# A change to a kernel

A Trainium2 kernel in raw Bass. Each change is traced through the code before it is run; then its result is given, and at the end why.

## The inputs

From the reference program:

~~~python
kernel_name = 'mk_seq_postln_d1_jaxref_r8_e687d2'
_drawn_inputs = setup_inputs
def setup_inputs(seed: int=0):
    np.random.seed(seed)
    _w = jnp.asarray
    def _L0_attn_setup():
        import jax, jax.numpy as jnp
        import numpy as np
        DIM = 128
        HEADS = 16
        HEAD_DIM = DIM // HEADS
        FEAT = 32
        B, N = (4, 512)
        def _elu1(x):
            return jnp.where(x > 0, x + 1.0, jnp.exp(x))
        key = jax.random.key(seed)
        k_x, k_qkv, k_proj, k_wo, k_bo = jax.random.split(key, 5)
        x = jax.random.normal(k_x, (B, N, DIM), dtype=jnp.float32)
        w_qkv = jax.random.normal(k_qkv, (DIM, 3 * DIM), dtype=jnp.float32) * (1.0 / np.sqrt(DIM))
        proj_matrix = jax.random.normal(k_proj, (HEADS, HEAD_DIM, FEAT), dtype=jnp.float32) * (1.0 / np.sqrt(HEAD_DIM))
        w_out = jax.random.normal(k_wo, (DIM, DIM), dtype=jnp.float32) * (1.0 / np.sqrt(DIM))
        b_out = jax.random.normal(k_bo, (DIM,), dtype=jnp.float32) * 0.01
        return {'x': x, 'w_qkv': w_qkv, 'proj_matrix': proj_matrix, 'w_out': w_out, 'b_out': b_out}
    _L0_attn_in = _L0_attn_setup()
    def _L0_ffn_setup():
        import jax, jax.numpy as jnp
        import numpy as np
        B, S, H, F, E = (4, 256, 128, 512, 8)
        key = jax.random.key(seed)
        ks = jax.random.split(key, 8)
        s = 1.0 / np.sqrt(H)
        sf = 1.0 / np.sqrt(F)
        return {'x': jax.random.normal(ks[0], (B, S, H), jnp.float32), 'wr': jax.random.uniform(ks[1], (H, E), jnp.float32, -s, s), 'br': jax.random.uniform(ks[2], (E,), jnp.float32, -s, s), 'w1': jax.random.uniform(ks[3], (E, H, F), jnp.float32, -s, s), 'b1': jax.random.uniform(ks[4], (E, F), jnp.float32, -s, s), 'w2': jax.random.uniform(ks[5], (E, F, H), jnp.float32, -sf, sf), 'b2': jax.random.uniform(ks[6], (E, H), jnp.float32, -sf, sf)}
    _L0_ffn_in = _L0_ffn_setup()
    _d = {'L0_attn_x': _L0_attn_in['x'], 'L0_attn_w_qkv': _L0_attn_in['w_qkv'], 'L0_attn_proj_matrix': _L0_attn_in['proj_matrix'], 'L0_attn_w_out': _L0_attn_in['w_out'], 'L0_attn_b_out': _L0_attn_in['b_out'], 'L0_ffn_wr': _L0_ffn_in['wr'], 'L0_ffn_br': _L0_ffn_in['br'], 'L0_ffn_w1': _L0_ffn_in['w1'], 'L0_ffn_b1': _L0_ffn_in['b1'], 'L0_ffn_w2': _L0_ffn_in['w2'], 'L0_ffn_b2': _L0_ffn_in['b2']}
    _x0 = _d['L0_attn_x']
    _d['L0_attn_x'] = jax.random.normal(jax.random.fold_in(jax.random.key(seed), 1), (4, 1024, 128), dtype=_x0.dtype)
    del _x0
    return _d
def setup_inputs(seed=0):
    import zlib
    import numpy as np
    out = dict(_drawn_inputs(seed))
    spreads = {}
    factors = {'L0_ffn_b1': 3.144}
    for name, (base, spread) in spreads.items():
        noise = np.random.default_rng([zlib.crc32(name.encode()), seed]).standard_normal(out[name].shape)
        drawn = base * np.exp(spread * noise) if base else spread * noise
        out[name] = jnp.asarray(drawn.astype(out[name].dtype))
    for name, factor in factors.items():
        out[name] = (out[name] * factor).astype(out[name].dtype)
    return out
~~~

## The kernel

This version passes the check below. Parts that the changes do not touch are left out, as marked.

~~~python
from contextlib import ExitStack
import concourse.bass as bass
from concourse import mybir
F32 = mybir.dt.float32
F32R = mybir.dt.float32r
BF16 = mybir.dt.bfloat16
I32 = mybir.dt.int32
U32 = mybir.dt.uint32
ALU = mybir.AluOpType
ACT = mybir.ActivationFunctionType
AX = mybir.AxisListType
ENG = mybir.EngineType
P = 128
LN_EPS = 1e-5
DEN_EPS = 1e-8
def build(nc, x, w_qkv, proj, w_out, b_out, wr, br, w1, b1, w2, b2, out):
    B, N, D = x.shape
    H, HD, F = proj.shape
    E, _, FF = w1.shape
    T = B * N // P
    TB = N // P
    GT = 4
    G = T // GT
    NF = H * F
    C = NF // P
    HC = H // C
    CD = HC * HD
    FC = FF // P
    NT = T + E - 1
    CAP = B * N + P
    RW = D + 4
    NO_TOKEN = 1 << 20
# ... lines 33 to 36 left out
    sorted_rows = nc.dram_tensor("sorted_rows", [E * CAP, RW], F32, kind="Internal").ap()
    ctx = ExitStack()
    with ctx:
        def sb(name, shape, dt=F32):
            return ctx.enter_context(nc.sbuf_tensor(name, shape, dt))
        def sem(name):
            return ctx.enter_context(nc.semaphore(name))
        pair = [ctx.enter_context(nc.psum_tensor(f"pair{i}", [P, 1024], F32)) for i in range(2)]
        bank = [pair[i // 2][:, (i % 2) * 512:(i % 2 + 1) * 512] for i in range(4)]
        bank += [ctx.enter_context(nc.psum_tensor(f"bank{i}", [P, 512], F32)) for i in range(4, 8)]
        ident = sb("ident", [P, P])
        before = sb("before", [P, P], BF16)
        ones_bf = sb("ones_bf", [P, P], BF16)
        head_mask = sb("head_mask", [P, H])
        wqkv_sb = sb("wqkv_sb", [P, 3 * D])
        proj_sb = sb("proj_sb", [P, F])
# ... lines 53 to 55 left out
        wkv_part = sb("wkv_part", [P, 2, NF + D], F32R)
        block_mask = sb("block_mask", [P, 2 * D])
        ones_kv = sb("ones_kv", [P, CD])
        den_eps = sb("den_eps", [P, 1])
        zero = sb("zero", [P, 1])
# ... lines 61 to 65 left out
        w1_part = sb("w1_part", [P, 2, E * FF], F32R)
        w2_sb = sb("w2_sb", [P, E * FF])
        b12_sb = sb("b12_sb", [P, E * (FF + D)])
        minus_half = sb("minus_half", [P, GT])
        expert_no = sb("expert_no", [P, E])
        region = sb("region", [P, E])
        xr = sb("xr", [P, 2, GT, D])
        xT_all = sb("xT_all", [P, 2, T * P], F32R)
        kfeat = sb("kfeat", [P, 2, NF])
        vals = sb("vals", [P, 2, D])
        kvT = sb("kvT", [P, 2 * D])
        kv_diag = sb("kv_diag", [P, B * 2 * D])
        QB = 3
        XR = 4
        xg = sb("xg", [P, 2, GT, D])
        qexp = sb("qexp", [P, QB, 512])
# ... lines 82 to 119 left out
        XS = 12
        NY = 4
# ... lines 122 to 145 left out
        x_turned = sem("x_turned")
        xT_high = sem("xT_high")
        xT_low = sem("xT_low")
        kv_pre = sem("kv_pre")
        k_exp = sem("k_exp")
        k_min = sem("k_min")
        k_done = sem("k_done")
        v_ready = sem("v_ready")
        kv_added = sem("kv_added")
        kvT_kept = sem("kvT_kept")
        kvT_turned = sem("kvT_turned")
        kv_kept = sem("kv_kept")
        xg_loaded = [sem("xg_loaded0"), sem("xg_loaded1")]
        xb_done = sem("xb_done")
        q_pre = sem("q_pre")
# ... lines 161 to 212 left out
        TAB_STEPS = 15
        def reach(eng, s, count):
            if not isinstance(count, int) or count > 0:
                eng.wait_ge(s, count)
        def offset(eng, kind, table, t, most):
            return nc.values_load(table[0:1, t:t + 1], engines=(kind,), min_val=0, max_val=most,
                                  skip_runtime_bounds_check_because="made on the chip from counts that add up")
        def product(out, weights, moving, spans, stop=True):
            for w, m in ((0, 0), (0, 1), (1, 0)):
                for to, of in spans:
                    last = nc.tensor.matmul(out[:, to], weights[:, w, :], moving[:, m, of], start=(w + m == 0), stop=(w == 1))
            return last
        LEAD1, LAG1 = 2, 3
        HALF = NF // 2
        kv_spans = [(slice(0, HALF), slice(0, HALF)), (slice(512, 512 + HALF + D), slice(HALF, NF + D))]
        keys = [pair[i][:, :].rearrange("p (a f) -> p a f", a=2)[:, :, 0:HALF] for i in range(2)]
        values = [pair[i][:, 512 + HALF:512 + HALF + D] for i in range(2)]
        xT_bank = [bank[4], bank[5]]
        kv_bank, kvT_bank = bank[6], bank[7]
        kexp = qexp[:, 0:2, :]
        hid, hT = qfeat[:, 0, 0:2, :], qfeat[:, 0, 2:4, :]
        q_bank = [bank[0], bank[1], bank[2]]
        num_bank, den_bank = bank[3], bank[4]
        o_bank, t2_bank, s_bank = bank[5], bank[6], bank[7]
        BY_RELU = (0, 2)
        xs_bank = [bank[0], bank[1]]
        h_bank = [bank[2], bank[3]]
        hT_bank = [bank[4], bank[5]]
        y_bank = [bank[6], bank[7]]
        PASS2 = range(0, G + 5)
        block = ctx.enter_context(nc.Block())
        @block.sync
        def _(sp):
            sp.dma_start(wqkv_sb[:, :], w_qkv).then_inc(const_in, 16)
            sp.dma_start(proj_sb[:, :], proj.rearrange("h d f -> (h d) f")).then_inc(const_in, 16)
            sp.dma_start(xr[:, 0, :, :], x_groups[0]).then_inc(x_loaded[0], 16)
            sp.dma_start(xr[:, 1, :, :], x_groups[1]).then_inc(x_loaded[1], 16)
            sp.dma_start(wout_sb[:, :], w_out).then_inc(const_in, 16)
            sp.dma_start(bout_sb[:, :], b_out.rearrange("(a d) -> a d", a=1).to_broadcast([P, D])).then_inc(const_in, 16)
            sp.dma_start(wr_sb[:, :], wr).then_inc(const_in, 16)
            sp.dma_start(br_sb[:, :], br.rearrange("(a d) -> a d", a=1).to_broadcast([P, E])).then_inc(const_in, 16)
            w1_rows = w1.rearrange("e h f -> (e h) f")
            for i in range(2, max(G, E + 2)):
                if i < G:
                    sp.wait_ge(x_turned, (i - 1) * GT)
                    sp.dma_start(xr[:, i % 2, :, :], x_groups[i]).then_inc(x_loaded[i % 2], 16)
                if i - 2 < E:
                    e = i - 2
                    reach(sp, w1_ready, e - 1)
                    sp.dma_start(w1_raw[:, e % 2, :], w1_rows[e * P:(e + 1) * P, :]).then_inc(w1_loaded[e % 2], 16)
            sp.dma_start(w2_sb[:, :].rearrange("p (e c h) -> p e c h", e=E, c=FC),
                         w2.rearrange("e (c p) h -> p e c h", p=P)).then_inc(ffn_in, 16)
            b12 = b12_sb[:, :].rearrange("p (e f) -> p e f", e=E)
            sp.dma_start(b12[:, :, 0:FF], b1.unsqueeze(0).to_broadcast([P, E, FF])).then_inc(ffn_in, 16)
            sp.dma_start(b12[:, :, FF:FF + D], b2.unsqueeze(0).to_broadcast([P, E, D])).then_inc(ffn_in, 16)
            for g in range(G):
                reach(sp, res_ready, g - 1)
                sp.dma_start(xg[:, g % 2, :, :], x_groups[g]).then_inc(xg_loaded[g % 2], 16)
            sp.wait_ge(tab_step, TAB_STEPS)
            sp.wait_ge(pool_consts, 1)
            for e in range(E):
                at = sp.value_load(pad_at[0:1, e:e + 1], min_val=0, max_val=E * CAP - P)
                sp.dma_start(sorted_rows[bass.ds(at, P), :], pad_rows[:, :]).then_inc(padded, 16)
            sp.wait_ge(padded, 16 * E)
            for i in range(XR):
                sp.wait_ge(scattered[i], 16 * GT * G // XR)
            for t in range(NT):
                reach(sp, xs_turned, t - XS + 1)
                if t >= XS:
                    sp.wait_ge(stored[t % NY], 16 * ((t - XS) // NY + 1))
                at = offset(sp, ENG.SP, row_tab, t, E * CAP - P)
                sp.dma_start(xs[:, t % XS, :], sorted_rows[bass.ds(at, P), :]).then_inc(xs_loaded[t % XS], 16)
        @block.gpsimd
        def _(pool):
# ... lines 287 to 326 left out
            def residual_base(g):
                par = g % 2
                if g == 0:
                    pool.wait_ge(const_in, 16 * 6)
                pool.wait_ge(xg_loaded[par], 16 * (g // 2 + 1))
                g_.tensor_tensor(xg[:, par, :, :], xg[:, par, :, :],
                                 bout_sb[:, :].unsqueeze(1).to_broadcast([P, GT, D]), ALU.add).then_inc(xb_done, 1)
            def inverse_deviation(g):
                par = g % 2
                pool.wait_ge(ve_ready, g + 1)
                reach(pool, x1_ready, g - 1)
                g_.tensor_tensor(rstd[:, par, :], var_eps[:, par, :], minus_half[:, :], ALU.pow).then_inc(rstd_ready, 1)
            def token_numbers(g):
                ring = g % XR
                if g >= XR:
                    pool.wait_ge(scattered[ring], 16 * GT * (g // XR))
                g_.iota(x1[:, ring, :, D:D + 1].bitcast(I32), pattern=[[P, GT], [0, 1]], base=g * GT * P,
                        channel_multiplier=1).then_inc(number_ready, 1)
            def scatter(g, tiles):
                ring = g % XR
                pool.wait_ge(dest_ready, g + 1)
                pool.wait_ge(x1_ready, g + 1)
                pool.wait_ge(number_ready, g + 1)
                for i in tiles:
                    g_.indirect_dma_start(out=sorted_rows, out_offset=bass.IndirectOffsetOnAxis(ap=dest[:, ring, i:i + 1], axis=0),
                                          in_=x1[:, ring, i, :], in_offset=None).then_inc(scattered[ring], 16)
            for s in PASS2:
                if 0 <= s - 2 < G:
                    token_numbers(s - 2)
                if 0 <= s - 4 < G:
                    scatter(s - 4, range(GT // 2))
                if 0 <= s - 2 < G:
                    inverse_deviation(s - 2)
                if 0 <= s - 4 < G:
                    scatter(s - 4, range(GT // 2, GT))
                if s < G:
                    residual_base(s)
            pool.wait_ge(tab_step, TAB_STEPS)
            pool.wait_ge(ffn_in, 16 * 3)
            last_token = pool.to_reg(B * N - 1)
            for s in range(1, NT + 2):
                if s - 1 < NT:
                    t = s - 1
                    pool.wait_ge(ve3_ready, t + 1)
# ... lines 371 to 381 left out
        def _(pe):
# ... lines 383 to 385 left out
            for i in range(2):
                nc.tensor.transpose(bank[0][:, i * P:(i + 1) * P], wqkv_sb[:, i * D:(i + 1) * D], ident[:, :]).then_inc(w_turned, 1)
            pe.wait_ge(w_turn_kept, 1)
            pe.wait_ge(proj_ready, 1)
            for i in (1, 0):
                mm(bank[1 + i][:, :], wT[:, i, :], proj_diag[:, :, :].rearrange("p h f -> p (h f)"),
                   start=True, stop=True).then_inc(w_feat_pre, 1)
            pe.wait_ge(w_high, 3)
            pe.wait_ge(w_low, 3)
            def turn(t):
                b = t // TB
                pe.wait_ge(x_loaded[(t // GT) % 2], 16 * (b + 1))
                reach(pe, xT_low, t - 1)
                nc.tensor.transpose(xT_bank[t % 2][:, 0:P], xr[:, (t // GT) % 2, t % GT, :], ident[:, :]).then_inc(x_turned, 1)
            def keys_values(t):
                pe.wait_ge(xT_high, t + 1)
                pe.wait_ge(xT_low, t + 1)
                reach(pe, k_done, t - 1)
                reach(pe, v_ready, t - 1)
                product(pair[t % 2], xT_all[:, :, t * P:(t + 1) * P], wkv_part, kv_spans).then_inc(kv_pre, 1)
            def add_kv(t):
                b = t // TB
                pe.wait_ge(k_done, t + 1)
                pe.wait_ge(v_ready, t + 1)
                if t % TB == 0:
                    reach(pe, kvT_kept, b)
                for a in range(2):
                    for k in range(C):
                        heads = slice(k * CD, (k + 1) * CD)
                        last = mm(kv_bank[heads, a * P:(a + 1) * P], ones_kv[:, :] if a else vals[:, t % 2, heads],
                                  kfeat[:, t % 2, k * P:(k + 1) * P],
                                  start=(t % TB == 0 and a == 0), stop=(t % TB == TB - 1), skip_group_check=True)
                last.then_inc(kv_added, 1)
            def turn_kv(b):
                pe.wait_ge(kvT_kept, b + 1)
                reach(pe, kv_kept, b)
                for a in range(2):
                    last = nc.tensor.transpose(kvT_bank[:, a * P:(a + 1) * P], kvT[:, a * P:(a + 1) * P], ident[:, :])
                last.then_inc(kvT_turned, 1)
            for s in range(-LEAD1, T + LAG1):
                if 0 <= s + 2 < T:
                    turn(s + 2)
                if 0 <= s + 1 < T:
                    keys_values(s + 1)
                if 0 <= s < T:
                    add_kv(s)
                if s >= 2 and (s - 2) % TB == TB - 1:
                    turn_kv((s - 2) // TB)
            def q_chunk(g, k):
                n = g * C + k
                reach(pe, q_done, n - QB + 1)
                product(q_bank[n % QB], wq_part[:, :, k * P:(k + 1) * P], xT_all[:, :, g * 512:(g + 1) * 512],
                        [(slice(0, 512), slice(0, 512))]).then_inc(q_pre, 1)
            def attend(g):
                b = g * GT // TB
                pe.wait_ge(q_done, C * (g + 1))
                pe.wait_ge(kv_kept, B)
                reach(pe, attnT_ready, g)
                for a in range(2):
                    for k in range(C):
                        heads = slice(k * CD, (k + 1) * CD)
                        at = (b * 2 + a) * D + k * CD
                        last = mm((den_bank, num_bank)[a == 0][heads, :], kv_diag[:, at:at + CD], qfeat[:, g % 2, k, :],
                                  start=True, stop=True, skip_group_check=True)
                last.then_inc(attn_pre, 1)
            def project(g):
                pe.wait_ge(attnT_ready, g + 1)
                reach(pe, res_ready, g)
                for i in range(GT):
                    last = mm(o_bank[:, i * P:(i + 1) * P], attnT[:, g % 2, i * P:(i + 1) * P], wout_sb[:, :],
                              start=True, stop=True)
                last.then_inc(out_pre, 1)
            def turn_x1(g):
                pe.wait_ge(x1_ready, g + 1)
                reach(pe, x1T_ready, g)
                for i in range(GT):
                    last = nc.tensor.transpose(t2_bank[:, i * P:(i + 1) * P], x1[:, g % XR, i, 0:D], ident[:, :])
                last.then_inc(x1_turned, 1)
            def scores(g):
                pe.wait_ge(x1T_ready, g + 1)
                reach(pe, next_ready, g)
                for i in range(GT):
                    last = mm(s_bank[:, i * E:(i + 1) * E], x1T[:, g % 2, i * P:(i + 1) * P], wr_sb[:, :],
                              start=True, stop=True)
                last.then_inc(score_pre, 1)
            def ranks(g):
                pe.wait_ge(onehot_ready, g + 1)
                slots = s_bank[:, 64:64 + (GT + 1) * E]
                mm(slots, before[:, :], onehot[:, :, :].rearrange("p i e -> p (i e)"), start=True, stop=False)
                for i in range(GT):
                    last = mm(s_bank[:, 64 + (i + 1) * E:64 + (GT + 1) * E], ones_bf[:, :],
                              onehot[:, i:i + 1, :].to_broadcast([P, GT - i, E]), start=False, stop=(i == GT - 1))
                last.then_inc(rank_pre, 1)
            for s in PASS2:
                if s < G:
                    q_chunk(s, 0)
                if 0 <= s - 4 < G:
                    ranks(s - 4)
                if 0 <= s - 3 < G:
                    turn_x1(s - 3)
                if 0 <= s - 2 < G:
                    project(s - 2)
                if 0 <= s - 1 < G:
                    attend(s - 1)
                if s < G:
                    q_chunk(s, 1)
                if 0 <= s - 3 < G:
                    scores(s - 3)
                if s < G:
                    q_chunk(s, 2)
                    q_chunk(s, 3)
            pe.wait_ge(tab_step, TAB_STEPS)
            pe.wait_ge(ffn_in, 16 * 3)
            pe.wait_ge(w1_ready, E)
            pe.wait_ge(w1_high, E)
            w_at = {}
            def weights_of(t):
                w_at[t] = offset(pe, ENG.PE, w_tab, t, (E - 1) * FF)
            def turn(t):
                pe.wait_ge(xs_loaded[t % XS], 16 * (t // XS + 1))
                reach(pe, xsT_low, t - 1)
                nc.tensor.transpose(xs_bank[t % 2][:, 0:P], xs[:, t % XS, 0:D], ident[:, :]).then_inc(xs_turned, 1)
            def up(t):
                pe.wait_ge(xsT_high, t + 1)
                pe.wait_ge(xsT_low, t + 1)
                reach(pe, hid_ready, t - 1)
                product(h_bank[t % 2], xsT[:, t % 2, :, :], w1_part, [(slice(0, FF), bass.ds(w_at[t], FF))]).then_inc(hid_pre, 1)
            def turn_hidden(t):
                pe.wait_ge(hid_ready, t + 1)
                reach(pe, hT_ready, t - 1)
                for k in range(FC):
                    last = nc.tensor.transpose(hT_bank[t % 2][:, k * P:(k + 1) * P], hid[:, t % 2, k * P:(k + 1) * P], ident[:, :])
                last.then_inc(hid_turned, 1)
            def down(t):
                pe.wait_ge(hT_ready, t + 1)
                reach(pe, yx_ready, t - 1)
                for k in range(FC):
                    last = mm(y_bank[t % 2][:, 0:D], hT[:, t % 2, k * P:(k + 1) * P], w2_sb[:, bass.ds(w_at[t] + k * D, D)],
                              start=(k == 0), stop=(k == FC - 1))
                last.then_inc(y_pre, 1)
            for s in range(-2, NT + 1):
                if s + 2 < NT:
# ... lines 528 to 537 left out
        def _(act):
            a_ = nc.scalar
            a_.preload_act_table_set("natural_log_exp_and_others")
            act.wait_ge(w_turned, 2)
            a_.copy(wT[:, :, :].rearrange("p a b -> p (a b)"), bank[0][:, 0:2 * P]).then_inc(w_turn_kept, 1)
            a_.copy(wkv_part[:, 0, NF:NF + D], wqkv_sb[:, 2 * D:3 * D]).then_inc(w_high, 1)
            for i in (1, 0):
                act.wait_ge(w_feat_pre, 2 - i)
                a_.copy((wq_part, wkv_part)[i][:, 0, 0:NF], bank[1 + i][:, :]).then_inc(w_high, 1)
            act.wait_ge(pool_consts, 1)
            def keep_xT(t):
                act.wait_ge(x_turned, t + 1)
                a_.copy(xT_all[:, 0, t * P:(t + 1) * P], xT_bank[t % 2][:, 0:P]).then_inc(xT_high, 1)
            def exp_keys(t):
                act.wait_ge(kv_pre, t + 1)
                reach(act, k_done, t - 1)
                a_.activation(kexp[:, t % 2, :].rearrange("p (a f) -> p a f", a=2), keys[t % 2], ACT.Exp).then_inc(k_exp, 1)
            def keep_values(t):
                reach(act, kv_added, t - 1)
                a_.copy(vals[:, t % 2, :], values[t % 2]).then_inc(v_ready, 1)
            def keep_kvT(b):
                act.wait_ge(kv_added, (b + 1) * TB)
                reach(act, kvT_turned, b)
                a_.copy(kvT[:, :], kv_bank[:, 0:2 * P]).then_inc(kvT_kept, 1)
            for s in range(-LEAD1, T + LAG1):
                if 0 <= s + 2 < T:
                    keep_xT(s + 2)
                if 0 <= s + 1 < T:
                    exp_keys(s + 1)
                    keep_values(s + 1)
                if 0 <= s < T and s % TB == TB - 1:
                    keep_kvT(s // TB)
            def exp_q(g, k):
                n = g * C + k
                act.wait_ge(q_pre, n + 1)
                reach(act, q_done, n - QB + 1)
                if k in BY_RELU:
                    a_.activation(qexp[:, n % QB, :], q_bank[n % QB][:, :], ACT.Relu, bias=zero[:, :], scale=-1.0).then_inc(q_neg, 1)
                    act.wait_ge(q_neg, g * len(BY_RELU) + BY_RELU.index(k) + 1)
                    a_.activation(qexp[:, n % QB, :], qexp[:, n % QB, :], ACT.Exp, bias=zero[:, :], scale=-1.0).then_inc(q_exp, 1)
                else:
                    a_.activation(qexp[:, n % QB, :], q_bank[n % QB][:, :], ACT.Exp).then_inc(q_exp, 1)
            def inverse(g):
                act.wait_ge(attn_pre, g + 1)
                reach(act, rden_ready, g - 1)
                a_.activation(den_inv[:, g % 2, :], den_bank[:, :], ACT.Ln, bias=den_eps[:, :]).then_inc(log_ready, 1)
                act.wait_ge(log_ready, g + 1)
                a_.activation(den_inv[:, g % 2, :], den_inv[:, g % 2, :], ACT.Exp, bias=zero[:, :], scale=-1.0).then_inc(inv_ready, 1)
            def layer_norm(g):
                par = g % 2
                act.wait_ge(shift_ready, g + 1)
                act.wait_ge(number_ready, g + 1)
                for i in range(GT):
                    last = a_.activation(x1[:, g % XR, i, 0:D], res[:, par, i, :], ACT.Identity,
                                         bias=shift[:, par, i:i + 1], scale=rstd[:, par, i:i + 1])
                last.then_inc(x1_ready, 1)
            def keep_x1T(g):
                act.wait_ge(x1_turned, g + 1)
                reach(act, score_pre, g - 1)
                a_.copy(x1T[:, g % 2, :], t2_bank[:, :]).then_inc(x1T_ready, 1)
            for s in PASS2:
                if s < G:
                    exp_q(s, 0)
                if 0 <= s - 3 < G:
                    keep_x1T(s - 3)
                if 0 <= s - 1 < G:
                    inverse(s - 1)
                if s < G:
                    exp_q(s, 1)
                    exp_q(s, 2)
                if 0 <= s - 2 < G:
                    layer_norm(s - 2)
                if s < G:
                    exp_q(s, 3)
            for s in range(-2, NT + 2):
                if s + 2 < NT:
                    t = s + 2
                    act.wait_ge(xs_turned, t + 1)
                    reach(act, hid_pre, t - 1)
                    a_.copy(xsT[:, t % 2, 0, :], xs_bank[t % 2][:, 0:P]).then_inc(xsT_high, 1)
                if 0 <= s < NT:
                    t = s
                    act.wait_ge(hid_turned, t + 1)
                    reach(act, y_pre, t - 1)
                    a_.activation(hT[:, t % 2, :], hT_bank[t % 2][:, :], ACT.Gelu).then_inc(hT_ready, 1)
                if s >= 2:
                    t = s - 2
                    act.wait_ge(shift3_ready, t + 1)
                    if t >= NY:
                        act.wait_ge(stored[t % NY], 16 * (t // NY))
                    a_.activation(y[:, t % NY, :], res3[:, t % 2, :], ACT.Identity, bias=shift3[:, t % 2, :],
                                  scale=rstd3[:, t % 2, :]).then_inc(y_ready, 1)
        @block.vector
        def _(dve):
# ... lines 632 to 639 left out
            for i in (1, 0):
                dve.wait_ge(w_high, 3 - i)
                part = (wq_part, wkv_part)[i]
                v.tensor_tensor(part[:, 1, 0:NF], bank[1 + i][:, :], part[:, 0, 0:NF].bitcast(F32), ALU.subtract).then_inc(w_low, 1)
            def low_part(t):
                dve.wait_ge(xT_high, t + 1)
                v.tensor_tensor(xT_all[:, 1, t * P:(t + 1) * P], xT_bank[t % 2][:, 0:P], xT_all[:, 0, t * P:(t + 1) * P].bitcast(F32),
                                ALU.subtract).then_inc(xT_low, 1)
            def features(t):
                dve.wait_ge(k_exp, t + 1)
                v.tensor_scalar(kexp[:, t % 2, :], kexp[:, t % 2, :], 1.0, None, ALU.min).then_inc(k_min, 1)
                reach(dve, kv_added, t - 1)
                dve.wait_ge(k_min, t + 1)
                dve.wait_ge(v_ready, t + 1)
                v.scalar_tensor_tensor(kfeat[:, t % 2, :].rearrange("p (a f) -> p a f", a=2), keys[t % 2], 1.0,
                                       kexp[:, t % 2, :].rearrange("p (a f) -> p a f", a=2), ALU.add, ALU.max).then_inc(k_done, 1)
            def keep_kv(b):
                dve.wait_ge(kvT_turned, b + 1)
                v.tensor_tensor(kv_diag[:, b * 2 * D:(b + 1) * 2 * D], kvT_bank[:, 0:2 * P], block_mask[:, :],
                                ALU.mult).then_inc(kv_kept, 1)
            for s in range(-LEAD1, T + LAG1):
                if 0 <= s + 2 < T:
                    low_part(s + 2)
                if 0 <= s + 1 < T:
                    features(s + 1)
                if s >= 3 and (s - 3) % TB == TB - 1:
                    keep_kv((s - 3) // TB)
            def q_features(g, k):
                n = g * C + k
                dve.wait_ge(q_exp, n + 1)
                reach(dve, attn_pre, g - 1)
                if k in BY_RELU:
                    v.scalar_tensor_tensor(qfeat[:, g % 2, k, :], q_bank[n % QB][:, :], 0.0, qexp[:, n % QB, :],
                                           ALU.max, ALU.add).then_inc(q_done, 1)
                else:
                    v.tensor_scalar(qexp[:, n % QB, :], qexp[:, n % QB, :], 1.0, None, ALU.min).then_inc(q_min, 1)
                    dve.wait_ge(q_min, g * (C - len(BY_RELU)) + k // 2 + 1)
                    v.scalar_tensor_tensor(qfeat[:, g % 2, k, :], q_bank[n % QB][:, :], 1.0, qexp[:, n % QB, :],
                                           ALU.add, ALU.max).then_inc(q_done, 1)
            def normalise_attn(g):
                dve.wait_ge(inv_ready, g + 1)
                v.scalar_tensor_tensor(newton[:, :], den_bank[:, :], DEN_EPS, den_inv[:, g % 2, :],
                                       ALU.add, ALU.mult).then_inc(newton_ready, 1)
                dve.wait_ge(newton_ready, g + 1)
                v.scalar_tensor_tensor(newton[:, :], newton[:, :], 2.0, den_inv[:, g % 2, :],
                                       ALU.subtract, ALU.mult).then_inc(rden_ready, 1)
                dve.wait_ge(rden_ready, g + 1)
                reach(dve, out_pre, g - 1)
                v.scalar_tensor_tensor(attnT[:, g % 2, :], num_bank[:, :], -1.0, newton[:, :],
                                       ALU.mult, ALU.mult).then_inc(attnT_ready, 1)
            def residual(g):
                par = g % 2
                dve.wait_ge(out_pre, g + 1)
                dve.wait_ge(xb_done, g + 1)
                reach(dve, x1_ready, g - 1)
                v.tensor_tensor(res[:, par, :, :], o_bank[:, :].rearrange("p (i d) -> p i d", i=GT), xg[:, par, :, :],
                                ALU.add).then_inc(res_ready, 1)
                dve.wait_ge(res_ready, g + 1)
                for i in range(GT):
                    last = v.bn_stats(stats[:, i, :], res[:, par, i, :])
                last.then_inc(stats_ready, 1)
                dve.wait_ge(stats_ready, g + 1)
                for i in range(GT):
                    last = v.bn_aggr(mean_var[:, par, i, :], stats[:, i, :])
                last.then_inc(mv_ready, 1)
                dve.wait_ge(mv_ready, g + 1)
                v.tensor_scalar(var_eps[:, par, :], mean_var[:, par, :, 1], LN_EPS, None, ALU.add).then_inc(ve_ready, 1)
            def shift_of(g):
                par = g % 2
                dve.wait_ge(rstd_ready, g + 1)
                reach(dve, x1_ready, g - 1)
                v.scalar_tensor_tensor(shift[:, par, :], mean_var[:, par, :, 0], -1.0, rstd[:, par, :],
                                       ALU.mult, ALU.mult).then_inc(shift_ready, 1)
            def route(g):
                dve.wait_ge(score_pre, g + 1)
                v.tensor_tensor(score[:, :, :], s_bank[:, 0:GT * E].rearrange("p (i e) -> p i e", e=E),
                                br_sb[:, :].unsqueeze(1).to_broadcast([P, GT, E]), ALU.add).then_inc(score_ready, 1)
                dve.wait_ge(score_ready, g + 1)
                for i in range(GT):
                    last = v.max(top[:, i, :], score[:, i, :])
                last.then_inc(top_ready, 1)
                dve.wait_ge(top_ready, g + 1)
                for i in range(GT):
                    last = v.max_index(top_at[:, i, :], top[:, i, :], score[:, i, :])
                last.then_inc(top_at_ready, 1)
                dve.wait_ge(top_at_ready, g + 1)
                v.tensor_tensor(onehot[:, 0:GT, :], expert_no[:, :].unsqueeze(1).to_broadcast([P, GT, E]),
                                top_at[:, :, 0:1].to_broadcast([P, GT, E]), ALU.is_equal).then_inc(onehot_ready, 1)
            def rows(g):
                ring = g % XR
                dve.wait_ge(rank_pre, g + 1)
                if g:
                    dve.wait_ge(next_ready, g)
                slots = s_bank[:, 64:64 + (GT + 1) * E].rearrange("p (i e) -> p i e", e=E)
                v.tensor_tensor(row_of[:, :, :], slots[:, 0:GT, :], next_row[:, :].unsqueeze(1).to_broadcast([P, GT, E]),
                                ALU.add).then_inc(row_ready, 1)
                dve.wait_ge(row_ready, g + 1)
                v.tensor_tensor(next_row[:, :], slots[:, GT, :], next_row[:, :], ALU.add).then_inc(next_ready, 1)
                v.tensor_tensor(row_pick[:, :, :], row_of[:, :, :], onehot[:, 0:GT, :], ALU.mult).then_inc(pick_ready, 1)
                dve.wait_ge(pick_ready, g + 1)
                if g >= XR:
                    dve.wait_ge(scattered[ring], 16 * GT * (g // XR))
                with nc.allow_low_precision(reason="row numbers are exact integers"):
                    v.tensor_reduce(dest[:, ring, :], row_pick[:, :, :], AX.X, ALU.add).then_inc(dest_ready, 1)
            for s in PASS2:
                if 0 <= s - 4 < G:
                    rows(s - 4)
                if s < G:
                    q_features(s, 0)
                if 0 <= s - 2 < G:
                    residual(s - 2)
                if s < G:
                    q_features(s, 1)
                if 0 <= s - 2 < G:
                    shift_of(s - 2)
                if 0 <= s - 1 < G:
                    normalise_attn(s - 1)
                if s < G:
                    q_features(s, 2)
                if 0 <= s - 3 < G:
                    route(s - 3)
                if s < G:
                    q_features(s, 3)
            done = [0]
            def then(ins):
                done[0] += 1
                ins.then_inc(tab_step, 1)
                dve.wait_ge(tab_step, done[0])
# ... lines 768 to 820 left out
_INS = ['L0_attn_x', 'L0_attn_w_qkv', 'L0_attn_proj_matrix', 'L0_attn_w_out', 'L0_attn_b_out', 'L0_ffn_wr',
        'L0_ffn_br', 'L0_ffn_w1', 'L0_ffn_b1', 'L0_ffn_w2', 'L0_ffn_b2']
_OUTS = [((4, 1024, 128), 'float32')]
def kernel(**inputs):
# ... lines 825 to 830 left out
    for name in _INS:
        a = _np.ascontiguousarray(inputs[name])
        arrays[f"in_{name}_dram"] = a
        args.append(nc.dram_tensor(f"in_{name}_dram", a.shape, _mybir.dt.from_np(a.dtype), kind="ExternalInput").ap())
    for i, (shape, dtype) in enumerate(_OUTS):
        dt = _mybir.dt.from_np(_np.dtype(dtype))
        args.append(nc.dram_tensor(f"out_{i}_dram", shape, dt, kind="ExternalOutput").ap())
# ... lines 838 to 842 left out
~~~

## The check

Each version is built for the chip and then run in the instruction-level simulator with its race detector on. The run must end, and the outputs must be finite and agree with the reference within bounds. A version can fail by a data race, a semaphore race, a deadlock, NaN or inf, wrong values, a read of memory that it has not written, or a refusal by the build. The simulator fills memory that was never written with NaN and refuses most reads of bytes that still belong to an earlier tile.

## Change 1, to the kernel above

~~~diff
--- before.py
+++ after.py
@@ -41,9 +41,9 @@
             return ctx.enter_context(nc.sbuf_tensor(name, shape, dt))
         def sem(name):
             return ctx.enter_context(nc.semaphore(name))
-        pair = [ctx.enter_context(nc.psum_tensor(f"pair{i}", [P, 1024], F32)) for i in range(2)]
-        bank = [pair[i // 2][:, (i % 2) * 512:(i % 2 + 1) * 512] for i in range(4)]
-        bank += [ctx.enter_context(nc.psum_tensor(f"bank{i}", [P, 512], F32)) for i in range(4, 8)]
+        pair = [ctx.enter_context(nc.psum_tensor(f"pair{i}", [P, 1024], F32)) for i in range(3)]
+        bank = [pair[i // 2][:, (i % 2) * 512:(i % 2 + 1) * 512] for i in range(6)]
+        bank += [ctx.enter_context(nc.psum_tensor(f"bank{i}", [P, 512], F32)) for i in range(6, 8)]
         ident = sb("ident", [P, P])
         before = sb("before", [P, P], BF16)
         ones_bf = sb("ones_bf", [P, P], BF16)
@@ -69,10 +69,11 @@
         minus_half = sb("minus_half", [P, GT])
         expert_no = sb("expert_no", [P, E])
         region = sb("region", [P, E])
+        VB = 4
         xr = sb("xr", [P, 2, GT, D])
         xT_all = sb("xT_all", [P, 2, T * P], F32R)
         kfeat = sb("kfeat", [P, 2, NF])
-        vals = sb("vals", [P, 2, D])
+        vals = sb("vals", [P, VB, D])
         kvT = sb("kvT", [P, 2 * D])
         kv_diag = sb("kv_diag", [P, B * 2 * D])
         QB = 3
@@ -149,6 +150,7 @@
         kv_pre = sem("kv_pre")
         k_exp = sem("k_exp")
         k_min = sem("k_min")
+        k_neg = sem("k_neg")
         k_done = sem("k_done")
         v_ready = sem("v_ready")
         kv_added = sem("kv_added")
@@ -222,14 +224,13 @@
                 for to, of in spans:
                     last = nc.tensor.matmul(out[:, to], weights[:, w, :], moving[:, m, of], start=(w + m == 0), stop=(w == 1))
             return last
-        LEAD1, LAG1 = 2, 3
         HALF = NF // 2
         kv_spans = [(slice(0, HALF), slice(0, HALF)), (slice(512, 512 + HALF + D), slice(HALF, NF + D))]
-        keys = [pair[i][:, :].rearrange("p (a f) -> p a f", a=2)[:, :, 0:HALF] for i in range(2)]
-        values = [pair[i][:, 512 + HALF:512 + HALF + D] for i in range(2)]
-        xT_bank = [bank[4], bank[5]]
-        kv_bank, kvT_bank = bank[6], bank[7]
-        kexp = qexp[:, 0:2, :]
+        keys = [pair[i][:, :].rearrange("p (a f) -> p a f", a=2)[:, :, 0:HALF] for i in range(3)]
+        values = [pair[i][:, 512 + HALF:512 + HALF + D] for i in range(3)]
+        kvT_part = [pair[i][:, HALF:512] for i in range(3)]
+        kv_bank, xT_bank = bank[6], bank[7]
+        kexp = qexp
         hid, hT = qfeat[:, 0, 0:2, :], qfeat[:, 0, 2:4, :]
         q_bank = [bank[0], bank[1], bank[2]]
         num_bank, den_bank = bank[3], bank[4]
@@ -239,7 +240,7 @@
         h_bank = [bank[2], bank[3]]
         hT_bank = [bank[4], bank[5]]
         y_bank = [bank[6], bank[7]]
-        PASS2 = range(0, G + 5)
+        PASS2 = range(0, G + 3)
         block = ctx.enter_context(nc.Block())
         @block.sync
         def _(sp):
@@ -354,13 +355,12 @@
                 if 0 <= s - 2 < G:
                     token_numbers(s - 2)
                 if 0 <= s - 4 < G:
-                    scatter(s - 4, range(GT // 2))
+                    scatter(s - 4, range(GT))
                 if 0 <= s - 2 < G:
                     inverse_deviation(s - 2)
-                if 0 <= s - 4 < G:
-                    scatter(s - 4, range(GT // 2, GT))
                 if s < G:
                     residual_base(s)
+            scatter(G - 1, range(GT))
             pool.wait_ge(tab_step, TAB_STEPS)
             pool.wait_ge(ffn_in, 16 * 3)
             last_token = pool.to_reg(B * N - 1)
@@ -395,14 +395,14 @@
             def turn(t):
                 b = t // TB
                 pe.wait_ge(x_loaded[(t // GT) % 2], 16 * (b + 1))
-                reach(pe, xT_low, t - 1)
-                nc.tensor.transpose(xT_bank[t % 2][:, 0:P], xr[:, (t // GT) % 2, t % GT, :], ident[:, :]).then_inc(x_turned, 1)
+                reach(pe, xT_low, t)
+                nc.tensor.transpose(xT_bank[:, 0:P], xr[:, (t // GT) % 2, t % GT, :], ident[:, :]).then_inc(x_turned, 1)
             def keys_values(t):
                 pe.wait_ge(xT_high, t + 1)
                 pe.wait_ge(xT_low, t + 1)
-                reach(pe, k_done, t - 1)
-                reach(pe, v_ready, t - 1)
-                product(pair[t % 2], xT_all[:, :, t * P:(t + 1) * P], wkv_part, kv_spans).then_inc(kv_pre, 1)
+                reach(pe, k_done, t - 2)
+                reach(pe, v_ready, t - 2)
+                product(pair[t % 3], xT_all[:, :, t * P:(t + 1) * P], wkv_part, kv_spans).then_inc(kv_pre, 1)
             def add_kv(t):
                 b = t // TB
                 pe.wait_ge(k_done, t + 1)
@@ -412,25 +412,26 @@
                 for a in range(2):
                     for k in range(C):
                         heads = slice(k * CD, (k + 1) * CD)
-                        last = mm(kv_bank[heads, a * P:(a + 1) * P], ones_kv[:, :] if a else vals[:, t % 2, heads],
+                        last = mm(kv_bank[heads, a * P:(a + 1) * P], ones_kv[:, :] if a else vals[:, t % VB, heads],
                                   kfeat[:, t % 2, k * P:(k + 1) * P],
                                   start=(t % TB == 0 and a == 0), stop=(t % TB == TB - 1), skip_group_check=True)
                 last.then_inc(kv_added, 1)
             def turn_kv(b):
+                t = (b + 1) * TB + 2
                 pe.wait_ge(kvT_kept, b + 1)
-                reach(pe, kv_kept, b)
+                pe.wait_ge(k_done, min(t - 2, T))
                 for a in range(2):
-                    last = nc.tensor.transpose(kvT_bank[:, a * P:(a + 1) * P], kvT[:, a * P:(a + 1) * P], ident[:, :])
+                    last = nc.tensor.transpose(kvT_part[t % 3][:, a * P:(a + 1) * P], kvT[:, a * P:(a + 1) * P], ident[:, :])
                 last.then_inc(kvT_turned, 1)
-            for s in range(-LEAD1, T + LAG1):
+            for s in range(-3, T + 1):
+                if s + 3 < T:
+                    turn(s + 3)
+                if s >= TB and s % TB == 0:
+                    turn_kv(s // TB - 1)
                 if 0 <= s + 2 < T:
-                    turn(s + 2)
-                if 0 <= s + 1 < T:
-                    keys_values(s + 1)
+                    keys_values(s + 2)
                 if 0 <= s < T:
                     add_kv(s)
-                if s >= 2 and (s - 2) % TB == TB - 1:
-                    turn_kv((s - 2) // TB)
             def q_chunk(g, k):
                 n = g * C + k
                 reach(pe, q_done, n - QB + 1)
@@ -479,21 +480,22 @@
             for s in PASS2:
                 if s < G:
                     q_chunk(s, 0)
-                if 0 <= s - 4 < G:
-                    ranks(s - 4)
                 if 0 <= s - 3 < G:
                     turn_x1(s - 3)
+                if s < G:
+                    q_chunk(s, 1)
                 if 0 <= s - 2 < G:
                     project(s - 2)
+                if 0 <= s - 3 < G:
+                    scores(s - 3)
+                if s < G:
+                    q_chunk(s, 2)
                 if 0 <= s - 1 < G:
                     attend(s - 1)
                 if s < G:
-                    q_chunk(s, 1)
+                    q_chunk(s, 3)
                 if 0 <= s - 3 < G:
-                    scores(s - 3)
-                if s < G:
-                    q_chunk(s, 2)
-                    q_chunk(s, 3)
+                    ranks(s - 3)
             pe.wait_ge(tab_step, TAB_STEPS)
             pe.wait_ge(ffn_in, 16 * 3)
             pe.wait_ge(w1_ready, E)
@@ -547,26 +549,33 @@
             act.wait_ge(pool_consts, 1)
             def keep_xT(t):
                 act.wait_ge(x_turned, t + 1)
-                a_.copy(xT_all[:, 0, t * P:(t + 1) * P], xT_bank[t % 2][:, 0:P]).then_inc(xT_high, 1)
+                a_.copy(xT_all[:, 0, t * P:(t + 1) * P], xT_bank[:, 0:P]).then_inc(xT_high, 1)
             def exp_keys(t):
                 act.wait_ge(kv_pre, t + 1)
-                reach(act, k_done, t - 1)
-                a_.activation(kexp[:, t % 2, :].rearrange("p (a f) -> p a f", a=2), keys[t % 2], ACT.Exp).then_inc(k_exp, 1)
+                reach(act, k_done, t - 2)
+                e = kexp[:, t % 3, :].rearrange("p (a f) -> p a f", a=2)
+                if t % 2:
+                    a_.activation(e, keys[t % 3], ACT.Relu, bias=zero[:, :], scale=-1.0).then_inc(k_neg, 1)
+                    act.wait_ge(k_neg, t // 2 + 1)
+                    a_.activation(kexp[:, t % 3, :], kexp[:, t % 3, :], ACT.Exp, bias=zero[:, :], scale=-1.0).then_inc(k_exp, 1)
+                else:
+                    a_.activation(e, keys[t % 3], ACT.Exp).then_inc(k_exp, 1)
             def keep_values(t):
-                reach(act, kv_added, t - 1)
-                a_.copy(vals[:, t % 2, :], values[t % 2]).then_inc(v_ready, 1)
+                reach(act, kv_added, t - VB + 1)
+                a_.copy(vals[:, t % VB, :], values[t % 3]).then_inc(v_ready, 1)
             def keep_kvT(b):
                 act.wait_ge(kv_added, (b + 1) * TB)
                 reach(act, kvT_turned, b)
                 a_.copy(kvT[:, :], kv_bank[:, 0:2 * P]).then_inc(kvT_kept, 1)
-            for s in range(-LEAD1, T + LAG1):
+            for s in range(-3, T):
+                if s + 3 < T:
+                    keep_xT(s + 3)
+                if s > 0 and s % TB == 0:
+                    keep_kvT(s // TB - 1)
                 if 0 <= s + 2 < T:
-                    keep_xT(s + 2)
-                if 0 <= s + 1 < T:
-                    exp_keys(s + 1)
-                    keep_values(s + 1)
-                if 0 <= s < T and s % TB == TB - 1:
-                    keep_kvT(s // TB)
+                    exp_keys(s + 2)
+                    keep_values(s + 2)
+            keep_kvT(B - 1)
             def exp_q(g, k):
                 n = g * C + k
                 act.wait_ge(q_pre, n + 1)
@@ -600,15 +609,15 @@
                     exp_q(s, 0)
                 if 0 <= s - 3 < G:
                     keep_x1T(s - 3)
+                if s < G:
+                    exp_q(s, 1)
+                    exp_q(s, 2)
                 if 0 <= s - 1 < G:
                     inverse(s - 1)
                 if s < G:
-                    exp_q(s, 1)
-                    exp_q(s, 2)
+                    exp_q(s, 3)
                 if 0 <= s - 2 < G:
                     layer_norm(s - 2)
-                if s < G:
-                    exp_q(s, 3)
             for s in range(-2, NT + 2):
                 if s + 2 < NT:
                     t = s + 2
@@ -643,27 +652,33 @@
                 v.tensor_tensor(part[:, 1, 0:NF], bank[1 + i][:, :], part[:, 0, 0:NF].bitcast(F32), ALU.subtract).then_inc(w_low, 1)
             def low_part(t):
                 dve.wait_ge(xT_high, t + 1)
-                v.tensor_tensor(xT_all[:, 1, t * P:(t + 1) * P], xT_bank[t % 2][:, 0:P], xT_all[:, 0, t * P:(t + 1) * P].bitcast(F32),
+                v.tensor_tensor(xT_all[:, 1, t * P:(t + 1) * P], xT_bank[:, 0:P], xT_all[:, 0, t * P:(t + 1) * P].bitcast(F32),
                                 ALU.subtract).then_inc(xT_low, 1)
             def features(t):
+                e, f, k = [a.rearrange("p (a f) -> p a f", a=2) if a is not keys[t % 3] else a
+                           for a in (kexp[:, t % 3, :], kfeat[:, t % 2, :], keys[t % 3])]
                 dve.wait_ge(k_exp, t + 1)
-                v.tensor_scalar(kexp[:, t % 2, :], kexp[:, t % 2, :], 1.0, None, ALU.min).then_inc(k_min, 1)
+                if t % 2 == 0:
+                    v.tensor_scalar(kexp[:, t % 3, :], kexp[:, t % 3, :], 1.0, None, ALU.min).then_inc(k_min, 1)
+                    dve.wait_ge(k_min, t // 2 + 1)
+                if t > TB and t % TB == 2:
+                    keep_kv(t // TB - 1)
                 reach(dve, kv_added, t - 1)
-                dve.wait_ge(k_min, t + 1)
                 dve.wait_ge(v_ready, t + 1)
-                v.scalar_tensor_tensor(kfeat[:, t % 2, :].rearrange("p (a f) -> p a f", a=2), keys[t % 2], 1.0,
-                                       kexp[:, t % 2, :].rearrange("p (a f) -> p a f", a=2), ALU.add, ALU.max).then_inc(k_done, 1)
+                if t % 2:
+                    v.scalar_tensor_tensor(f, k, 0.0, e, ALU.max, ALU.add).then_inc(k_done, 1)
+                else:
+                    v.scalar_tensor_tensor(f, k, 1.0, e, ALU.add, ALU.max).then_inc(k_done, 1)
             def keep_kv(b):
                 dve.wait_ge(kvT_turned, b + 1)
-                v.tensor_tensor(kv_diag[:, b * 2 * D:(b + 1) * 2 * D], kvT_bank[:, 0:2 * P], block_mask[:, :],
+                v.tensor_tensor(kv_diag[:, b * 2 * D:(b + 1) * 2 * D], kvT_part[((b + 1) * TB + 2) % 3], block_mask[:, :],
                                 ALU.mult).then_inc(kv_kept, 1)
-            for s in range(-LEAD1, T + LAG1):
-                if 0 <= s + 2 < T:
-                    low_part(s + 2)
+            for s in range(-3, T - 1):
+                if s + 3 < T:
+                    low_part(s + 3)
                 if 0 <= s + 1 < T:
                     features(s + 1)
-                if s >= 3 and (s - 3) % TB == TB - 1:
-                    keep_kv((s - 3) // TB)
+            keep_kv(B - 1)
             def q_features(g, k):
                 n = g * C + k
                 dve.wait_ge(q_exp, n + 1)
@@ -742,22 +757,21 @@
                 with nc.allow_low_precision(reason="row numbers are exact integers"):
                     v.tensor_reduce(dest[:, ring, :], row_pick[:, :, :], AX.X, ALU.add).then_inc(dest_ready, 1)
             for s in PASS2:
-                if 0 <= s - 4 < G:
-                    rows(s - 4)
+                if 0 <= s - 2 < G:
+                    normalise_attn(s - 2)
                 if s < G:
                     q_features(s, 0)
+                    q_features(s, 1)
                 if 0 <= s - 2 < G:
                     residual(s - 2)
-                if s < G:
-                    q_features(s, 1)
+                if 0 <= s - 3 < G:
+                    route(s - 3)
+                if s < G:
+                    q_features(s, 2)
                 if 0 <= s - 2 < G:
                     shift_of(s - 2)
-                if 0 <= s - 1 < G:
-                    normalise_attn(s - 1)
-                if s < G:
-                    q_features(s, 2)
                 if 0 <= s - 3 < G:
-                    route(s - 3)
+                    rows(s - 3)
                 if s < G:
                     q_features(s, 3)
             done = [0]
~~~

### Trace

**1. The diff, hunk by hunk.** Constants: T=32, TB=8, G=8, GT=4, C=4, B=4, NF=512, HALF=256, QB=3.
- PSUM: three `pair` tensors and banks 6 and 7; `bank[4]`, `bank[5]` become views of `pair[2]`.
- `vals` gets VB=4 slots; new semaphore `k_neg`.
- Views: `keys`, `values` over three pairs; `kvT_part[i] = pair[i][:, 256:512]`; `kv_bank`=bank 6; `xT_bank`=bank 7 alone; `kexp = qexp` (three slots).
- `PASS2` becomes range(0, 11); Pool scatters whole groups, with the last after the loop.
- PE pass 1: new waits in `turn`, `keys_values`, `turn_kv`; new loop range(-3, 33).
- PE pass 2: new order, with `ranks(s - 3)` at the end.
- ACT pass 1: odd tiles use Relu then Exp; `keep_kvT` moves. ACT pass 2 is reordered.
- DVE pass 1: `keep_kv` moves inside `features`, and the last one follows the loop. DVE pass 2 is reordered.

**2. Space.** PSUM is 3×4096 + 2×2048 = 16384 bytes per partition, exactly eight banks. `vals` grows by 2×128×4 = 1024 bytes. Every product span lies inside one bank: columns 0:256 and 512:896.

**3. Does the single `xT_bank` race?** `turn(t)` waits `reach(pe, xT_low, t)`, so `low_part(t-1)` has read bank 7. `low_part` waits `xT_high` t+1, so ACT's read precedes DVE's. For t=0 nothing is awaited and nothing is pending. Progress: at PE s=0, `turn(3)` needs `low_part(2)`, which DVE issues at s=-1, before `features(0)`. There is no cycle here.

**4. The three-deep pair ring.** `keys_values(t)` waits `k_done` and `v_ready` at t-2, so tile t-3, the last user of `pair[t % 3]`, is finished: t=3 waits for 1, t=31 for 29. `exp_keys(t)` reuses `kexp[t % 3]` after `k_done` t-2, also tile t-3. `vals[t % 4]` is reused after `kv_added` t-3, which covers tile t-4. `kfeat[t % 2]` waits `kv_added` t-1, covering tile t-2. Each ring is guarded.

**5. New counts and values.** For odd t, `k_neg` reaches t//2+1: t=1 gives 1, t=31 gives 16. `k_min` over even t: t=0 gives 1, t=30 gives 16. The odd form is exp(-relu(-x)) + max(x,0): for x>0 it is x+1, otherwise exp(x). The even form is max(x+1, min(exp(x),1)), the same function. `zero` is presumably set by Pool, in lines left out; ACT waits `pool_consts` first.

**6. `kvT_part` for a middle batch.** For b=0, t=10 and `kvT_part[1]` is `pair[1][:, 256:512]`. At PE s=8, `turn_kv(0)` waits `kvT_kept` 1 and `k_done` 8, so tile 7, the previous user of `pair[1]`, is done with that bank. `keys_values(10)` then writes columns 0:256 of the same bank. Could DVE's `keep_kv(0)` read the bank during that? It stands in `features(10)` after `dve.wait_ge(k_exp, t + 1)`, so the product has finished and ACT has read it. The product clears bits, not data, as the Trainium skill's PSUM page states, so the transposed columns survive. The next writer, `keys_values(13)`, waits `k_done` 11, incremented by an instruction behind `keep_kv(0)` on DVE. The middle batches are ordered.

**7. `kvT_part` for the last batch.** For b=3, t=34 and 34 % 3 = 1: `kvT_part[1]`, which is columns 256:512 of `bank[2]`. `turn_kv(3)` runs at PE s=32 after `kvT_kept` 4 and `k_done` 32. DVE reads it in the trailing `keep_kv(B - 1)`, after `kvT_turned` 4, and then increments `kv_kept` to 4. There is no `features(34)` or later `k_done` wait to protect this read.

What does PE do next? At s=32 neither `turn`, `keys_values` nor `add_kv` runs. Pass 2 starts at s=0 with `q_chunk(0, 0)`, `q_chunk(0, 1)`, `q_chunk(0, 2)`; the other calls are skipped, since s-1, s-2 and s-3 are negative. In `q_chunk` the sole wait is `reach(pe, q_done, n - QB + 1)`: counts -2, -1 and 0. `reach` waits only when count > 0, so none of the three waits.

`q_bank[2]` is `bank[2]`, and `q_chunk(0, 2)` writes columns 0:512, covering 256:512. Is there an indirect order with `keep_kv(3)`? Its only increment is `kv_kept`. PE waits for that in `attend(0)`, at s=1, and the old `reach(pe, kv_kept, b)` in `turn_kv` is gone. PE's last waits before the write are `kvT_kept` 4 and `k_done` 32, both satisfied before `keep_kv(3)` can start. So PE's write and DVE's read of the same columns are unordered. Two chunks of three matmuls separate them in time, but these give no ordering. The skill's PSUM page also calls two engines on one bank and quadrant at once a collision.

**8. Did the earlier arrangement have this?** There, `kvT_bank` was bank 7, outside `q_bank`; its next PE use, `s_bank` in `scores(0)`, came well after `attend(0)` and its `kv_kept` wait. The overlap is new.

**9. Pass 2 progress.** At trip s, DVE's `normalise_attn(s-2)` needs `inv_ready` from ACT's trip s-1, whose `attend(s-2)` is in PE trip s-1. `project(s-2)` follows. `attend(s-1)` needs `q_done` 4s, and `attnT_ready` s-1, given by that normalise. `ranks(s-3)` waits `onehot_ready` from `route(s-3)`, which follows `scores(s-3)`; before it `q_chunk(s,3)` needs `q_done` 4s+2, given by `q_features(s,1)`. `rows(s-3)` then gets `rank_pre`. Last trip s=10 serves g=7. No deadlock appears.

**10. Shared state in pass 2.** `scores(g)` waits `next_ready` g, so bank 7 is free; `onehot` is rewritten by `route(g+1)` only after `rows(g)` on the same engine. Pool's `scatter(s-4)` uses `dest` made one trip earlier, and `scatter(G - 1, ...)` covers group 7. These stay guarded.

**11. Weighing.** The forecast rests on step 7: `q_chunk(0, 2)` overwrites bank 2 with nothing ordering it after `keep_kv(3)`. If the read happened to come first the values would be right, but a race detector that follows semaphore order should report the pair. No earlier certain fault was found, so a data race is the expected first failure.

Verdict before the run: it fails with a data race (chance of passing: 10 in 100).

### Result

The version failed with a data race.

~~~text
PsumBankConflict: PSUM bank conflict (core 0): DVE READ(pair1) and the earlier PE WRITE(pair1) both use PSUM bank 2, partitions 0-31, and nothing orders them: the earlier instruction is PE instruction #501 and engine DVE is only synchronized with PE instructions through #492.
Prior Instruction I-1788 :  PE Matmult out=[dt.float32@pair1_set:[[1024, 128], [1, 512]]] in=[dt.float32r@xT_all_set:[[8192, 128], [1, 512]], dt.float32r@wq_part_set+768:[[1024, 128], [1, 128]]] start_tensor_calc=False stop_tensor_calc=True tile_size=(128, 128) tile_position=(0, 0)  update:S[q_pre]++1
Current Instruction I-5370 : DVE TensorTensor wait:S[kvT_turned]>=4 out=[dt.float32@kv_diag_set+768:[[1024, 128], [1, 256]]] in=[dt.float32@pair1_set+256:[[1024, 128], [1, 256]], dt.float32@block_mask_set:[[256, 128], [1, 256]]] op=AluOpType.mult  update:S[kv_kept]++1
~~~

## Trying a fix

Step 7 found it. `wq_part_set+768` with `stop_tensor_calc=True` is the third matmul of `q_chunk(0, 2)`, #501, nine after transpose #492; `kv_diag_set+768` with `kvT_turned` 4 is `keep_kv(3)`. The write to bank 2 must wait for `kv_kept` to reach B.

~~~diff
--- before.py
+++ after.py
@@ -436,4 +436,6 @@
                 n = g * C + k
                 reach(pe, q_done, n - QB + 1)
+                if n == 2:
+                    pe.wait_ge(kv_kept, B)
                 product(q_bank[n % QB], wq_part[:, :, k * P:(k + 1) * P], xT_all[:, :, g * 512:(g + 1) * 512],
                         [(slice(0, 512), slice(0, 512))]).then_inc(q_pre, 1)
~~~

`kv_kept` reaches 4 only when `keep_kv(3)` has read `pair[1]`, so PE's first write to `q_bank[2]` comes after it. That read needs only `kvT_turned` 4, which PE signals before pass 2, so the wait closes no cycle. The first two chunks use banks 0 and 1, whose readers `k_done` and `v_ready` cover. A fault in the reordered pass 2, hidden so far, is the remaining risk; recounting found none. Chance of passing: 88 in 100.

The patched version passed the check.

The pass confirms that the one wait closes the reported pair; the patched version was not run on a chip. It cures the fault: the write now follows the read. It gives up the overlap of `q_chunk(0, 2)` with `keep_kv(3)`; `q_chunk(0, 3)` already waited for `q_features(0, 0)`, which stands behind `keep_kv(3)` on DVE. A wait ahead of the `PASS2` loop would also serve, but holds two more chunks.

## Why change 1 failed

The Trainium skill's PSUM page decides it: two engines that use one bank and quadrant need an order, and here no semaphore gave it. Before the change `kvT_bank` was `bank[7]`; its next writer after the last batch, `scores(0)`, came after the `kv_kept` wait of `attend(0)`. A chip could be harmed, by a collision or by `kv_diag` taking overwritten data.

The trace in hindsight. The cause was right, and step 7 decided it.

Step 9 is false at "`q_chunk(s,3)` needs `q_done` 4s+2, given by `q_features(s,1)`". With n = 4s+3, n − 3 + 1 = 4s+1, given by `q_features(s,0)`. Its no-deadlock conclusion survives: the patched version, with the same order in pass 2, ran to its end in the simulator.

Step 5 took `zero` as set by Pool, in left-out lines.

To carry over. When a scratch result is moved into a rotating PSUM ring, recompute the slot for the last trip, where no later trip's wait protects the read, and check which other engine first uses that bank in the next phase and what orders that use after the read.
